# A change to a kernel

A Trainium2 kernel in Tile. Each change is traced through the code before it is run; then its result is given, and at the end why.

## The inputs

The reference program's inputs, by name, type and shape:

~~~text
x: float32 [3125, 96]
src: int32 [100000]
dst: int32 [100000]
edge_attr_4: float32 [100000, 4]
L1_gnn_W: float32 [96, 96]
L1_gnn_b: float32 [96]
L2_gnn_W_node: float32 [96, 96]
L2_gnn_b_node: float32 [96]
L2_gnn_g_node: float32 [96]
L2_gnn_beta_node: float32 [96]
L2_gnn_W_edge: float32 [4, 96]
L2_gnn_b_edge: float32 [96]
L2_gnn_g_edge: float32 [96]
L2_gnn_beta_edge: float32 [96]
L2_gnn_W_msg: float32 [288, 96]
L2_gnn_b_msg: float32 [96]
L2_gnn_g_msg: float32 [96]
L2_gnn_beta_msg: float32 [96]
L3_gnn_W1: float32 [96, 96]
L3_gnn_b1: float32 [96]
L3_gnn_a1: float32 [1]
L3_gnn_W2: float32 [96, 96]
L3_gnn_b2: float32 [96]
~~~

## The kernel

This version passes the check below. Parts that the changes do not touch are left out, as marked.

~~~python
import math
from contextlib import ExitStack
import concourse.bass as bass
import concourse.tile as tile
from concourse import mybir
from concourse._compat import with_exitstack
from concourse.masks import make_identity, make_upper_triangular
# ... lines 8 to 13 stand in the diff
PSUM = bass.MemoryType.PSUM
DRAM = bass.MemoryType.DRAM
P = 128
N, D, E = 3125, 96, 100000
NB = 25
NP = NB * P
EP, EC = 125, 800
GC = 8
GE = GC * P
NG = (E + NB * GE) // GE
NCH = NG * GC
HC = 4
REC = 8
SRC0 = 1600
AW = NP + 64
COLS = [(j * 512, min(512, NP - j * 512)) for j in range(7)]
KG = 5
FAR = 1 << 17
# ... lines 32 to 40 stand in the diff
    dram = ctx.enter_context(tc.tile_pool(name="dram", bufs=1, space=DRAM))
    small = ctx.enter_context(tc.tile_pool(name="small", bufs=2))
    A = dram.tile([NP, AW], F32, name="A")
    B = dram.tile([NP, NP], F32, name="B")
    recs = dram.tile([P * NCH, REC], F32, name="recs")
    Pt = dram.tile([NP, D], F32, name="Pt")
    Qt = dram.tile([NP, D], F32, name="Qt")
    Sd = dram.tile([NP, 2 * D], F32, name="Sd")
    ident = const.tile([P, P], F32, name="ident")
    make_identity(nc, ident)
    ones = const.tile([P, P], F32, name="ones")
    V.memset(ones, 1.0)
    lane = const.tile([P, P], F16, name="lane")
    G.iota(lane, pattern=[[1, P]], base=0, channel_multiplier=0, allow_small_or_imprecise_dtypes=True)
    part = const.tile([P, 1], F32, name="part")
    G.iota(part, pattern=[[0, 1]], base=0, channel_multiplier=1, allow_small_or_imprecise_dtypes=True)
    def load(name, shape, ap, dt=F32):
        t = const.tile(shape, dt, name=name)
        nc.sync.dma_start(t, ap)
        return t
    def column(name):
        return load("c_" + name, [D, 1], a[name].rearrange("(p o) -> p o", o=1))
    def spread(name, n=D):
        ap = a[name]
        return load("s_" + name, [P, n], bass.AP(tensor=ap.tensor, offset=ap.offset, ap=[[0, P], [1, n]]))
    def rsqrt(v, name, rows=P):
        n = v.shape[1]
        y = small.tile([P, n], F32, name=name, tag=f"rs_y{n}")[:rows]
        t = small.tile([P, n], F32, name=name + "_t", tag=f"rs_t{n}")[:rows]
        S.activation(t, v, AF.Sqrt)
        V.reciprocal(y, t)
        V.tensor_mul(t, y, y)
        V.tensor_mul(t, t, v)
        V.tensor_scalar(t, t, -0.5, 1.5, ALU.mult, ALU.add)
        V.tensor_mul(y, y, t)
        return y
    same = const.tile([P, NG], F32, name="same")
    row_out = const.tile([P, NG], I32, name="row_out")
    row_in = const.tile([P, NG], I32, name="row_in")
    W_edge = load("W_edge", [4, D], a["L2_gnn_W_edge"])
    b_edge = column("L2_gnn_b_edge")
    edge_mv = const.tile([D, 2], F32, name="edge_mv")
    with tc.tile_pool(name="sort", bufs=1) as sp, tc.tile_pool(name="sortw", bufs=2) as wp, \
            tc.tile_pool(name="sortp", bufs=1, space=PSUM) as pp, \
            tc.tile_pool(name="edgep", bufs=3, space=PSUM) as ep:
        di = sp.tile([EP, EC], I32, name="di")
        si = sp.tile([EP, EC], I32, name="si")
        ea = sp.tile([EP, EC * 4], F32, name="ea")
        nc.sync.dma_start(di, a["dst"].rearrange("(p c) -> p c", p=EP))
        nc.sync.dma_start(si, a["src"].rearrange("(p c) -> p c", p=EP))
        nc.sync.dma_start(ea, a["edge_attr_4"].rearrange("(p c) k -> p (c k)", p=EP))
        empty = sp.tile([P, NCH * REC], F32, name="empty")
        G.memset(empty, -1.0)
        nc.scalar.dma_start(recs.rearrange("(p s) k -> p (s k)", p=P), empty)
        tri = sp.tile([P, P], F32, name="tri")
        make_upper_triangular(nc, tri, val=1.0, diag=False)
        blk = sp.tile([EP, EC], F32, name="blk")
        ti = sp.tile([EP, EC], I32, name="ti")
        V.tensor_scalar(ti, di, 7, None, ALU.arith_shift_right)
        V.tensor_copy(blk, ti)
        rec = sp.tile([EP, EC, REC], F32, name="rec")
        V.tensor_copy(rec[:, :, 0:4], ea.rearrange("p (c k) -> p c k", k=4))
        V.tensor_scalar(rec[:, :, 4], si, -float(SRC0), None, ALU.add)
        ti2 = sp.tile([EP, EC], I32, name="ti2")
        V.tensor_scalar(ti2, di, 127, None, ALU.bitwise_and)
        V.tensor_copy(rec[:, :, 5], ti2)
        V.memset(rec[:, :, 6:8], 0.0)
        cnt = sp.tile([EP, NB], F32, name="cnt")
        slot = sp.tile([EP, EC], F32, name="slot")
        onesE = sp.tile([EP, EC], F32, name="onesE")
# ... lines 111 to 120 left out
        ptot = pp.tile([P, NB], F32, name="ptot")
        T.matmul(ptot, ones[:EP, :], cnt, start=True, stop=True)
        pbef = pp.tile([EP, NB], F32, name="pbef")
        T.matmul(pbef, tri[:EP, :EP], cnt, start=True, stop=True)
        ng = sp.tile([P, NB], F32, name="ng")
        ngi = sp.tile([P, NB], I32, name="ngi")
# ... lines 127 to 131 left out
        gb = sp.tile([P, NB + 1], F32, name="gb")
        V.memset(gb[:, 0:1], 0.0)
        V.tensor_tensor_scan(gb[:, 1:], ones[:, :NB], ng, 0.0, ALU.mult, ALU.add)
        off = sp.tile([EP, NB], F32, name="off")
# ... lines 136 to 140 left out
        slot_i = sp.tile([EP, EC], I32, name="slot_i")
        addr = sp.tile([EP, EC], I32, name="addr")
# ... lines 143 to 153 left out
        gi = sp.tile([P, NG + 1], F32, name="gi")
        G.iota(gi, pattern=[[1, NG + 1]], base=0, channel_multiplier=0, allow_small_or_imprecise_dtypes=True)
        gblk = sp.tile([P, NG + 1], F32, name="gblk")
# ... lines 157 to 161 left out
        gt = sp.tile([P, NG], F32, name="gt")
        gu = sp.tile([P, NG], F32, name="gu")
# ... lines 164 to 168 left out
        stats = sp.tile([D, 200, 6], F32, name="stats")
        for i in range(20):
            et = wp.tile([4, 5000], F32, name="et")
            nc.sync.dma_start(et, a["edge_attr_T"][:, i * 5000:(i + 1) * 5000])
            for j in range(10):
                ps = ep.tile([D, 500], F32, name="eps")
                T.matmul(ps, W_edge, et[:, j * 500:(j + 1) * 500], start=True, stop=True)
                r = wp.tile([D, 500], F32, name="er", bufs=3)
# ... lines 177 to 179 left out
    acc = None
    with tc.tile_pool(name="count", bufs=1) as cp, tc.tile_pool(name="onehot", bufs=12) as hp, \
            tc.tile_pool(name="acc", bufs=3) as ap_, tc.tile_pool(name="countp", bufs=8, space=PSUM) as pp:
        rec = cp.tile([P, NCH, REC], F32, name="rec")
        nc.sync.dma_start(rec.rearrange("p c k -> p (c k)"), recs.rearrange("(p c) k -> p (c k)", p=P))
        node = cp.tile([P, NP], F16, name="node")
        G.iota(node, pattern=[[1, NP]], base=-SRC0, channel_multiplier=0, allow_small_or_imprecise_dtypes=True)
        acc = cp.tile([P, AW], F32, name="acc0")
# ... lines 188 to 191 left out
                o = hp.tile([P, NP], F16, name="hs")
                V.tensor_scalar(o, node, rec[:, c, 4:5], None, ALU.is_equal)
                hs.append(o)
                o = hp.tile([P, P], F16, name="hd")
                V.tensor_scalar(o, lane, rec[:, c, 5:6], None, ALU.is_equal)
                hd.append(o)
            new = ap_.tile([P, AW], F32, name="acc")
            G.memset(new[:, NP:], 0.0)
            for j, (c0, w) in enumerate(COLS):
                ps = pp.tile([P, 512], F32, name="cps")[:, :w]
# ... lines 202 to 209 left out
    nodes = ctx.enter_context(tc.tile_pool(name="nodes", bufs=1))
    work = ctx.enter_context(tc.tile_pool(name="work", bufs=2))
    LAST = N - (NB - 1) * P
    x = nodes.tile([P, NB, D], F32, name="x")
    h = nodes.tile([P, NB, D], F32, name="h")
    big = nodes.tile([P, NB, D], F32, name="big")
# ... lines 216 to 218 left out
    def over_d(t, b0=0, nb=NB):
        return t[:, b0:b0 + nb, None].to_broadcast([P, nb, D])
    def over_b(t, nb=NB):
        return t[:, None, :].to_broadcast([P, nb, D])
    def layernorm_relu():
        m = small.tile([P, NB], F32, name="ln_m")
        v = small.tile([P, NB], F32, name="ln_v")
        V.tensor_reduce(m, x, AX.X, ALU.add)
        V.tensor_scalar(m, m, 1.0 / D, None, ALU.mult)
        V.tensor_sub(h, x, over_d(m))
        S.activation(big, h, AF.Square)
        V.tensor_reduce(v, big, AX.X, ALU.add)
        V.tensor_scalar(v, v, 1.0 / D, LN_EPS, ALU.mult, ALU.add)
        r = rsqrt(v, "ln_r")
        V.scalar_tensor_tensor(h, h, 0.0, over_d(r), ALU.max, ALU.mult)
    def transposed(pool, pp, src, name):
        t = pool.tile([D, NP], F32, name=name)
        for c0, w in COLS:
            ps = pp.tile([P, 512], F32, name="tps", tag="row")[:D, :w]
            for s in range(w // P):
                T.transpose(ps[:, s * P:(s + 1) * P], src[:, c0 // P + s, :], ident)
            S.activation(t[:, c0:c0 + w], ps, AF.Copy)
        return t
    def hop(table, stream, pp, lhs, consume, kept=None, look=None, loops=False):
        for j, (c0, w) in enumerate(COLS):
# ... lines 244 to 260 left out
    def load_piece(pool, table, j, kg, name="piece"):
        c0, w = COLS[j]
# ... lines 263 to 266 left out
    def rows_of(pp, zT, w, rhs):
        ps = pp.tile([P, 4, P], F32, name="rps", tag="row", bufs=2)[:, :w // P, :rhs.shape[1]]
        for s in range(w // P):
            T.matmul(ps[:, s, :], zT[:, s * P:(s + 1) * P], rhs, start=True, stop=True)
        return ps
    layernorm_relu()
    cnt_dst = nodes.tile([P, NB], F32, name="cnt_dst")
    cnt_src = nodes.tile([P, NB], F32, name="cnt_src")
    with tc.tile_pool(name="l0", bufs=1) as lp, tc.tile_pool(name="l0u", bufs=2) as up, \
            tc.tile_pool(name="l0s", bufs=4) as stream, tc.tile_pool(name="l0p", bufs=2, space=PSUM) as pp:
        dp = lp.tile([P, NB, len(COLS)], F32, name="dp")
        nc.sync.dma_start(dp, A[:, NP:NP + len(COLS)].rearrange("(b p) c -> p b c", p=P))
        V.tensor_reduce(cnt_dst, dp, AX.X, ALU.add)
        dc = lp.tile([P, NB], F32, name="dc")
        V.tensor_scalar(dc, cnt_dst, 1.0, None, ALU.max)
        V.tensor_copy(dc, rsqrt(dc, "rs_dc"))
        kept = {(0, kg): load_piece(lp, A, 0, kg, name=f"kept{kg}") for kg in range(NB // KG)}
        raw = lp.tile([P, NB, D + 1], F32, name="raw")
# ... lines 285 to 287 left out
        def first(j, c0, w, ps):
            zT = work.tile([P, 512], F32, name="zT")[:D + 1, :w]
            S.activation(zT, ps[0], AF.Copy)
            V.tensor_copy(raw[:, c0 // P:(c0 + w) // P, :], rows_of(pp, zT, w, ident[:D + 1, :D + 1]))
# ... lines 292 to 295 left out
                ps = pp.tile([P, 4, P], F32, name="btp", bufs=2)[:, :w // P, :]
# ... lines 297 to 305 left out
        dr = lp.tile([P, NB], F32, name="dr")
        sc = lp.tile([P, NB], F32, name="sc")
        V.tensor_scalar(dr, cnt_src, 1.0, None, ALU.max)
        V.tensor_scalar(dr, rsqrt(dr, "rs_dr"), BETA, None, ALU.mult)
        V.tensor_mul(sc, dr, dc)
        V.tensor_scalar(dr, dr, 1.0 / THETA, None, ALU.mult)
        hs = lp.tile([P, NB, D], F32, name="hs0")
# ... lines 313 to 317 left out
        for step in range(1, K_HOPS):
            last = step == K_HOPS - 1
            new = x if last else up.tile([P, NB, D + 1], F32, name="u")[:, :, :D]
            def onward(j, c0, w, ps):
                b0, nb = c0 // P, w // P
                zT = work.tile([P, 512], F32, name="zT")[:D, :w]
                S.activation(zT, ps[0], AF.Copy)
                t = work.tile([P, 4, D], F32, name="wt")[:, :nb, :]
                V.tensor_mul(t, rows_of(pp, zT, w, ident[:D, :D]), over_d(dr if last else sc, b0, nb))
                V.tensor_add(new[:, b0:b0 + nb, :], t, (x if last else hs)[:, b0:b0 + nb, :])
# ... lines 328 to 330 left out
    W1 = load("W_l1", [D, D], a["L1_gnn_W"])
    b1 = spread("L1_gnn_b")
    with tc.tile_pool(name="l1", bufs=1) as lp, tc.tile_pool(name="l1s", bufs=6) as stream, \
            tc.tile_pool(name="l1p", bufs=2, space=PSUM) as pp:
        hT = transposed(lp, pp, h, "hT")
        ex = lp.tile([P, NB, D], F32, name="ex")
        em = lp.tile([P, NB, D], F32, name="em")
# ... lines 338 to 340 left out
        def attend(j, c0, w, ps):
            b0, nb = c0 // P, w // P
            den = work.tile([P, 512], F32, name="den")[:D, :w]
            V.tensor_scalar(den, ps[1], 1e-30, None, ALU.max)
            V.reciprocal(den, den)
            zT = work.tile([P, 512], F32, name="zT")[:D, :w]
            V.tensor_mul(zT, ps[0], den)
            V.tensor_add(zT, zT, hT[:, c0:c0 + w])
            t = work.tile([P, 4, D], F32, name="wt")[:, :nb, :]
            V.tensor_add(t, rows_of(pp, zT, w, W1), over_b(b1, nb))
            V.tensor_add(x[:, b0:b0 + nb, :], x[:, b0:b0 + nb, :], t)
        hop(B, stream, pp, [em, ex], attend)
    layernorm_relu()
    Wn = load("W_node", [D, D], a["L2_gnn_W_node"])
    Wm = [load(f"W_msg{i}", [D, D], a["L2_gnn_W_msg"][i * D:(i + 1) * D]) for i in range(3)]
    bn_, gn, en = column("L2_gnn_b_node"), column("L2_gnn_g_node"), column("L2_gnn_beta_node")
    ge, ee = column("L2_gnn_g_edge"), column("L2_gnn_beta_edge")
    gm, bm = spread("L2_gnn_g_msg"), spread("L2_gnn_beta_msg")
    b_msg = load("b_msg", [1, D], a["L2_gnn_b_msg"].rearrange("(o d) -> o d", o=1))
    def affine(mv, g_, b_, name):
        v = const.tile([D, 1], F32, name=name + "_s")
        t = const.tile([D, 1], F32, name=name + "_t")
        V.tensor_scalar(t, mv[:, 1:2], BN_EPS, None, ALU.add)
        V.tensor_mul(v, rsqrt(t, name + "_r", D), g_)
        V.tensor_mul(t, v, mv[:, 0:1])
        V.tensor_sub(t, b_, t)
        return v, t
    cb = nodes.tile([P, D], F32, name="cb")
    with tc.tile_pool(name="l2", bufs=1) as lp, tc.tile_pool(name="l2p", bufs=2, space=PSUM) as pp:
        hT = transposed(lp, pp, h, "hT")
        rT = lp.tile([D, NP], F32, name="rT")
        stats = lp.tile([D, len(COLS), 6], F32, name="nstats")
        for j, (c0, w) in enumerate(COLS):
            ps = pp.tile([P, 512], F32, name="nps", tag="hop0")[:D, :w]
# ... lines 375 to 377 left out
        mv = lp.tile([D, 2], F32, name="nmv")
        V.bn_aggr(mv, stats.rearrange("p a b -> p (a b)"))
        s_, t_ = affine(mv, gn, en, "nbn")
        V.tensor_scalar(rT, rT, s_, t_, ALU.mult, ALU.add)
        for c0, w in COLS:
# ... lines 383 to 385 left out
        s_, t_ = affine(edge_mv, ge, ee, "ebn")
        W3 = const.tile([D, D], F32, name="W3")
# ... lines 388 to 415 left out
    with tc.tile_pool(name="msg", bufs=1) as lp, tc.tile_pool(name="gath", bufs=4) as gp, \
# ... lines 417 to 424 left out
        for g in range(NG):
# ... lines 426 to 429 left out
            for half in range(GC // HC):
# ... lines 431 to 453 left out
                for c in range(HC):
                    cs = slice(c * P, (c + 1) * P)
                    T.matmul(ps[:, c, :], ef[:, cs], W3, start=True, stop=False)
                    T.matmul(ps[:, c, :], ohT[:, cs], qg, start=False, stop=True)
                t = wp.tile([P, HC, D], F32, name="mt")
                V.tensor_add(t, ps, pg)
                dd = wp.tile([P, HC, 2 * D], F32, name="dd")
                V.scalar_tensor_tensor(dd[:, :, :D], t, 0.0, over_b(cb, HC), ALU.max, ALU.subtract)
                S.activation(dd[:, :, D:], dd[:, :, :D], AF.Square)
                for c in range(HC):
                    T.matmul(seg, oh[:, c, :], dd[:, c, :], start=half == 0 and c == 0,
                             stop=half == GC // HC - 1 and c == HC - 1)
            new = wp.tile([P, 2 * D], F32, name="sacc")
            V.scalar_tensor_tensor(new, acc, same[:, g:g + 1], seg, ALU.mult, ALU.add)
            G.indirect_dma_start(
                out=Sd, out_offset=bass.IndirectOffsetOnAxis(ap=row_out[:, g:g + 1], axis=0),
                in_=new, in_offset=None, bounds_check=NP - 1, oob_is_err=False)
            acc = new
    with tc.tile_pool(name="agg", bufs=1) as lp, tc.tile_pool(name="aggp", bufs=2, space=PSUM) as pp:
        sd = lp.tile([P, NB, 2 * D], F32, name="sd")
        nc.sync.dma_start(sd, Sd.rearrange("(b p) d -> p b d", p=P))
        ps = pp.tile([P, 2 * D], F32, name="tot")
        for b in range(NB):
            T.matmul(ps, ones, sd[:, b, :], start=b == 0, stop=b == NB - 1)
        mean = lp.tile([P, 2 * D], F32, name="mean")
        V.tensor_scalar(mean, ps, 1.0 / E, None, ALU.mult)
        v = lp.tile([P, D], F32, name="mvar")
        V.tensor_mul(v, mean[:, :D], mean[:, :D])
        V.tensor_sub(v, mean[:, D:], v)
        V.tensor_scalar(v, v, 0.0, BN_EPS, ALU.max, ALU.add)
        gr = lp.tile([P, D], F32, name="gr")
        V.tensor_mul(gr, rsqrt(v, "rs_msg"), gm)
        sh = lp.tile([P, D], F32, name="sh")
        V.tensor_mul(sh, gr, mean[:, :D])
        V.tensor_sub(sh, bm, sh)
        V.tensor_mul(sd[:, :, :D], sd[:, :, :D], over_b(gr))
        V.tensor_add(x, x, sd[:, :, :D])
        V.tensor_mul(big, over_b(sh), over_d(cnt_dst))
        V.tensor_add(x, x, big)
    layernorm_relu()
    Wg = [load("W_g1", [D, D], a["L3_gnn_W1"]), load("W_g2", [D, D], a["L3_gnn_W2"])]
    bg = [spread("L3_gnn_b1"), spread("L3_gnn_b2")]
    a1 = spread("L3_gnn_a1", 1)
    with tc.tile_pool(name="l3", bufs=1) as lp, tc.tile_pool(name="l3s", bufs=6) as stream, \
            tc.tile_pool(name="l3p", bufs=2, space=PSUM) as pp:
        dv = lp.tile([P, NB], F32, name="dv")
        V.tensor_scalar(dv, cnt_dst, 1.0, None, ALU.add)
        V.tensor_copy(dv, rsqrt(dv, "rs_dv"))
        u = lp.tile([P, NB, D], F32, name="u3")
        u2 = lp.tile([P, NB, D], F32, name="u4")
        V.tensor_mul(u, h, over_d(dv))
        for layer in range(2):
            def conv(j, c0, w, ps):
                b0, nb = c0 // P, w // P
                zT = work.tile([P, 512], F32, name="zT")[:D, :w]
                S.activation(zT, ps[0], AF.Copy)
                t = work.tile([P, 4, D], F32, name="wt")[:, :nb, :]
                V.tensor_mul(t, rows_of(pp, zT, w, Wg[layer]), over_d(dv, b0, nb))
                V.tensor_add(t, t, over_b(bg[layer], nb))
                if layer == 0:
                    n = work.tile([P, 4, D], F32, name="wn")[:, :nb, :]
                    V.tensor_scalar(n, t, 0.0, a1, ALU.min, ALU.mult)
                    V.scalar_tensor_tensor(t, t, 0.0, n, ALU.max, ALU.add)
                    V.tensor_mul(u2[:, b0:b0 + nb, :], t, over_d(dv, b0, nb))
                    return
                V.tensor_add(t, t, x[:, b0:b0 + nb, :])
                if c0 + w <= N:
                    nc.scalar.dma_start(out[c0:c0 + w].rearrange("(b p) d -> p b d", p=P), t)
# ... lines 522 to 527 stand in the diff
    from concourse.bass_utils import run_bass_kernel_spmd
    nc = bacc.Bacc("TRN2", target_bir_lowering=False, num_devices=1)
    given = {name: np.ascontiguousarray(v) for name, v in inputs.items()}
    given["edge_attr_T"] = np.ascontiguousarray(given["edge_attr_4"].T)
    arrays, args = {}, {}
    for name, v in given.items():
        arrays[f"in_{name}"] = v
        args[name] = nc.dram_tensor(f"in_{name}", v.shape, mybir.dt.from_np(v.dtype), kind="ExternalInput").ap()
    out = nc.dram_tensor("out_0", (N, D), F32, kind="ExternalOutput").ap()
    with tile.TileContext(nc) as tc:
        gnn_kernel(tc, args, out)
    return run_bass_kernel_spmd(nc, [arrays], core_ids=[0]).results[0]["out_0"]
~~~

## The check

Each version is built for the chip and then run in the instruction-level simulator with its race detector on. The run must end, and the outputs must be finite and agree with the reference within bounds. A version can fail by a data race, a semaphore race, a deadlock, NaN or inf, wrong values, a read of memory that it has not written, or a refusal by the build. The simulator fills memory that was never written with NaN and refuses most reads of bytes that still belong to an earlier tile. Tile gives a tile its slot at its first write; tiles of one tag take their slots in the order in which the code first writes them, while other ready work may be reordered; a deadlock over slots is found when the kernel is built. The race detector takes semaphore waits and drains, with what follows from them, as order. Queue order serves between TensorE's matmuls and transposes, except in the row-tile case below; on another engine it does not order a compute instruction's write after an earlier compute instruction's read, whatever the distance. It also counts as data races, when nothing orders them, two engines on one PSUM bank and 32-partition quadrant, reads included; two matmuls from different row tiles of one tiling mode into one bank and quadrant; and two Pool instructions in which different Q7 cores both read or both write the same 16 partitions, the cores being counted from each operand's start partition. A wait on an engine's compute instruction covers its earlier compute instructions. Most reads of SBUF or PSUM bytes last written under another tensor's name are refused, padding included.

## Change 1, to the kernel above

~~~diff
--- before.py
+++ after.py
@@ -8,6 +8,8 @@
 F32 = mybir.dt.float32
 F16 = mybir.dt.float16
 I32 = mybir.dt.int32
+F8 = mybir.dt.float8e4
+U8 = mybir.dt.uint8
 AF = mybir.ActivationFunctionType
 ALU = mybir.AluOpType
 AX = mybir.AxisListType
@@ -32,9 +34,553 @@
 LN_EPS = 1e-5
 BN_EPS = 1e-5
 K_HOPS, ALPHA, BETA = 10, 0.1, 0.9
+TOP = 15
+EX0, EM0 = 1.2, 0.33
+U0 = 64.0
 THETA = BETA ** K_HOPS + ALPHA * sum(BETA ** i for i in range(K_HOPS))
 @with_exitstack
-def gnn_kernel(ctx: ExitStack, tc: tile.TileContext, a: dict, out: bass.AP):
+def narrow(ctx: ExitStack, tc: tile.TileContext, a: dict, out: bass.AP, flag: bass.AP):
+    nc = tc.nc
+    V, S, G, T = nc.vector, nc.scalar, nc.gpsimd, nc.tensor
+    const = ctx.enter_context(tc.tile_pool(name="const", bufs=1))
+    dram = ctx.enter_context(tc.tile_pool(name="dram", bufs=1, space=DRAM))
+    small = ctx.enter_context(tc.tile_pool(name="small", bufs=2))
+    A = dram.tile([NP, NP], U8, name="A")
+    deg = dram.tile([NP, 8], F32, name="deg")
+    recs = dram.tile([P * NCH, REC], F32, name="recs")
+    Pt = dram.tile([NP, D], F32, name="Pt")
+    Qt = dram.tile([NP, D], F32, name="Qt")
+    Sd = dram.tile([NP, 2 * D], F32, name="Sd")
+    ident = const.tile([P, P], F32, name="ident")
+    make_identity(nc, ident)
+    ones = const.tile([P, P], F32, name="ones")
+    V.memset(ones, 1.0)
+    lane = const.tile([P, P], F16, name="lane")
+    G.iota(lane, pattern=[[1, P]], base=0, channel_multiplier=0, allow_small_or_imprecise_dtypes=True)
+    ident8 = const.tile([P, P], F8, name="ident8")
+    V.tensor_copy(ident8, ident, saturate=False)
+    top = const.tile([P, 1], F32, name="top")
+    V.memset(top, -float(TOP))
+    over = const.tile([P, NG], F32, name="over")
+    part = const.tile([P, 1], F32, name="part")
+    G.iota(part, pattern=[[0, 1]], base=0, channel_multiplier=1, allow_small_or_imprecise_dtypes=True)
+    def load(name, shape, ap, dt=F32):
+        t = const.tile(shape, dt, name=name)
+        nc.sync.dma_start(t, ap)
+        return t
+    def column(name):
+        return load("c_" + name, [D, 1], a[name].rearrange("(p o) -> p o", o=1))
+    def spread(name, n=D):
+        ap = a[name]
+        return load("s_" + name, [P, n], bass.AP(tensor=ap.tensor, offset=ap.offset, ap=[[0, P], [1, n]]))
+    def rsqrt(v, name, rows=P):
+        n = v.shape[1]
+        y = small.tile([P, n], F32, name=name, tag=f"rs_y{n}")[:rows]
+        t = small.tile([P, n], F32, name=name + "_t", tag=f"rs_t{n}")[:rows]
+        S.activation(t, v, AF.Sqrt)
+        V.reciprocal(y, t)
+        V.tensor_mul(t, y, y)
+        V.tensor_mul(t, t, v)
+        V.tensor_scalar(t, t, -0.5, 1.5, ALU.mult, ALU.add)
+        V.tensor_mul(y, y, t)
+        return y
+    same = const.tile([P, NG], F32, name="same")
+    row_out = const.tile([P, NG], I32, name="row_out")
+    row_in = const.tile([P, NG], I32, name="row_in")
+    W_edge = load("W_edge", [4, D], a["L2_gnn_W_edge"])
+    b_edge = column("L2_gnn_b_edge")
+    edge_mv = const.tile([D, 2], F32, name="edge_mv")
+    with tc.tile_pool(name="sort", bufs=1) as sp, tc.tile_pool(name="sortw", bufs=2) as wp, \
+            tc.tile_pool(name="sortp", bufs=1, space=PSUM) as pp, \
+            tc.tile_pool(name="edgep", bufs=3, space=PSUM) as ep:
+        di = sp.tile([EP, EC], I32, name="di")
+        si = sp.tile([EP, EC], I32, name="si")
+        ea = sp.tile([EP, EC * 4], F32, name="ea")
+        nc.sync.dma_start(di, a["dst"].rearrange("(p c) -> p c", p=EP))
+        nc.sync.dma_start(si, a["src"].rearrange("(p c) -> p c", p=EP))
+        nc.sync.dma_start(ea, a["edge_attr_4"].rearrange("(p c) k -> p (c k)", p=EP))
+        empty = sp.tile([P, NCH * REC], F32, name="empty")
+        G.memset(empty, -1.0)
+        nc.scalar.dma_start(recs.rearrange("(p s) k -> p (s k)", p=P), empty)
+        tri = sp.tile([P, P], F32, name="tri")
+        make_upper_triangular(nc, tri, val=1.0, diag=False)
+        blk = sp.tile([EP, EC], F32, name="blk")
+        ti = sp.tile([EP, EC], I32, name="ti")
+        V.tensor_scalar(ti, di, 7, None, ALU.arith_shift_right)
+        V.tensor_copy(blk, ti)
+        rec = sp.tile([EP, EC, REC], F32, name="rec")
+        V.tensor_copy(rec[:, :, 0:4], ea.rearrange("p (c k) -> p c k", k=4))
+        V.tensor_scalar(rec[:, :, 4], si, -float(SRC0), None, ALU.add)
+        ti2 = sp.tile([EP, EC], I32, name="ti2")
+        V.tensor_scalar(ti2, di, 127, None, ALU.bitwise_and)
+        V.tensor_copy(rec[:, :, 5], ti2)
+        V.memset(rec[:, :, 6:8], 0.0)
+        cnt = sp.tile([EP, NB], F32, name="cnt")
+        slot = sp.tile([EP, EC], F32, name="slot")
+        onesE = sp.tile([EP, EC], F32, name="onesE")
+        V.memset(onesE, 1.0)
+        V.memset(slot, -1.0)
+        for b in range(NB):
+            m = wp.tile([EP, EC], F32, name="m")
+            c = wp.tile([EP, EC], F32, name="c")
+            V.tensor_scalar(m, blk, float(b), None, ALU.is_equal)
+            V.tensor_tensor_scan(c, onesE, m, 0.0, ALU.mult, ALU.add)
+            V.tensor_copy(cnt[:, b:b + 1], c[:, EC - 1:EC])
+            V.tensor_mul(c, c, m)
+            V.tensor_add(slot, slot, c)
+        ptot = pp.tile([P, NB], F32, name="ptot")
+        T.matmul(ptot, ones[:EP, :], cnt, start=True, stop=True)
+        pbef = pp.tile([EP, NB], F32, name="pbef")
+        T.matmul(pbef, tri[:EP, :EP], cnt, start=True, stop=True)
+        ng = sp.tile([P, NB], F32, name="ng")
+        ngi = sp.tile([P, NB], I32, name="ngi")
+        V.tensor_scalar(ng, ptot, float(GE - 1), None, ALU.add)
+        V.tensor_copy(ngi, ng)
+        V.tensor_scalar(ngi, ngi, GE.bit_length() - 1, None, ALU.arith_shift_right)
+        V.tensor_copy(ng, ngi)
+        V.tensor_scalar(ng, ng, 1.0, None, ALU.max)
+        gb = sp.tile([P, NB + 1], F32, name="gb")
+        V.memset(gb[:, 0:1], 0.0)
+        V.tensor_tensor_scan(gb[:, 1:], ones[:, :NB], ng, 0.0, ALU.mult, ALU.add)
+        off = sp.tile([EP, NB], F32, name="off")
+        V.scalar_tensor_tensor(off, gb[:EP, :NB], float(GE), pbef, ALU.mult, ALU.add)
+        for b in range(NB):
+            m = wp.tile([EP, EC], F32, name="m")
+            V.tensor_scalar(m, blk, float(b), off[:, b:b + 1], ALU.is_equal, ALU.mult)
+            V.tensor_add(slot, slot, m)
+        slot_i = sp.tile([EP, EC], I32, name="slot_i")
+        addr = sp.tile([EP, EC], I32, name="addr")
+        V.tensor_copy(slot_i, slot)
+        V.tensor_scalar(ti, slot_i, 127, None, ALU.bitwise_and)
+        V.tensor_scalar(ti2, slot_i, 7, None, ALU.arith_shift_right)
+        V.scalar_tensor_tensor(addr, ti, float(NCH), ti2, ALU.mult, ALU.add)
+        for c in range(EC):
+            ins = G.indirect_dma_start(
+                out=recs, out_offset=bass.IndirectOffsetOnAxis(ap=addr[:, c:c + 1], axis=0),
+                in_=rec[:, c, :], in_offset=None)
+            if c:
+                tc.declare_no_dep(ins.ins, group="recs", reason="each edge has a row of its own")
+            tc.add_to_no_dep_group("recs", ins.ins)
+        gi = sp.tile([P, NG + 1], F32, name="gi")
+        G.iota(gi, pattern=[[1, NG + 1]], base=0, channel_multiplier=0, allow_small_or_imprecise_dtypes=True)
+        gblk = sp.tile([P, NG + 1], F32, name="gblk")
+        V.memset(gblk, -1.0)
+        for b in range(NB + 1):
+            V.scalar_tensor_tensor(gblk, gi, gb[:, b:b + 1], gblk, ALU.is_ge, ALU.add)
+        V.memset(same[:, 0:1], 0.0)
+        V.tensor_tensor(same[:, 1:], gblk[:, 1:NG], gblk[:, :NG - 1], ALU.is_equal)
+        gt = sp.tile([P, NG], F32, name="gt")
+        gu = sp.tile([P, NG], F32, name="gu")
+        V.tensor_scalar(gt, gblk[:, :NG], float(P), part, ALU.mult, ALU.add)
+        V.tensor_tensor(gu, gblk[:, :NG], gblk[:, 1:], ALU.is_equal)
+        V.scalar_tensor_tensor(row_out, gu, float(FAR), gt, ALU.mult, ALU.add)
+        V.tensor_scalar(gu, gblk[:, :NG], float(NB - 1), float(P), ALU.min, ALU.mult)
+        V.tensor_scalar(row_in, gu, part, None, ALU.add)
+        stats = sp.tile([D, 200, 6], F32, name="stats")
+        for i in range(20):
+            et = wp.tile([4, 5000], F32, name="et")
+            nc.sync.dma_start(et, a["edge_attr_T"][:, i * 5000:(i + 1) * 5000])
+            for j in range(10):
+                ps = ep.tile([D, 500], F32, name="eps")
+                T.matmul(ps, W_edge, et[:, j * 500:(j + 1) * 500], start=True, stop=True)
+                r = wp.tile([D, 500], F32, name="er", bufs=3)
+                S.activation(r, ps, AF.Relu, bias=b_edge)
+                V.bn_stats(stats[:, i * 10 + j, :], r)
+        V.bn_aggr(edge_mv, stats.rearrange("p a b -> p (a b)"))
+    with tc.tile_pool(name="count", bufs=1) as cp, tc.tile_pool(name="onehot", bufs=12) as hp, \
+            tc.tile_pool(name="acc", bufs=3) as ap_, tc.tile_pool(name="countp", bufs=8, space=PSUM) as pp:
+        rec = cp.tile([P, NCH, REC], F32, name="rec")
+        nc.sync.dma_start(rec.rearrange("p c k -> p (c k)"), recs.rearrange("(p c) k -> p (c k)", p=P))
+        node = cp.tile([P, NP], F16, name="node")
+        G.iota(node, pattern=[[1, NP]], base=-SRC0, channel_multiplier=0, allow_small_or_imprecise_dtypes=True)
+        acc = cp.tile([P, NP], F32, name="acc0")
+        V.memset(acc, 0.0)
+        for g in range(NG):
+            hs, hd = [], []
+            for c in range(g * GC, g * GC + GC):
+                o = hp.tile([P, NP], F16, name="hs")
+                V.tensor_scalar(o, node, rec[:, c, 4:5], None, ALU.is_equal)
+                hs.append(o)
+                o = hp.tile([P, P], F16, name="hd")
+                V.tensor_scalar(o, lane, rec[:, c, 5:6], None, ALU.is_equal)
+                hd.append(o)
+            new = ap_.tile([P, NP], F32, name="acc")
+            sums = ap_.tile([P, 8], F32, name="sums")
+            G.memset(sums, 0.0)
+            for j, (c0, w) in enumerate(COLS):
+                ps = pp.tile([P, 512], F32, name="cps")[:, :w]
+                for i in range(GC):
+                    T.matmul(ps, hd[i], hs[i][:, c0:c0 + w], start=i == 0, stop=i == GC - 1)
+                V.scalar_tensor_tensor(new[:, c0:c0 + w], acc[:, c0:c0 + w], same[:, g:g + 1], ps,
+                                       ALU.mult, ALU.add, accum_out=sums[:, j:j + 1])
+            new8 = ap_.tile([P, NP], F8, name="new8")
+            S.activation(new8, new, AF.Copy, saturate=False)
+            junk = cp.tile([P, NP], F8, name="junk")
+            S.activation(junk, new, AF.Relu, bias=top, saturate=False, accum_out=over[:, g:g + 1])
+            G.indirect_dma_start(
+                out=A, out_offset=bass.IndirectOffsetOnAxis(ap=row_out[:, g:g + 1], axis=0),
+                in_=new8.bitcast(U8), in_offset=None, bounds_check=NP - 1, oob_is_err=False)
+            G.indirect_dma_start(
+                out=deg, out_offset=bass.IndirectOffsetOnAxis(ap=row_out[:, g:g + 1], axis=0),
+                in_=sums, in_offset=None, bounds_check=NP - 1, oob_is_err=False)
+            acc = new
+    some = small.tile([P, 1], F32, name="some")
+    V.tensor_reduce(some, over, AX.X, ALU.add)
+    with tc.tile_pool(name="flagp", bufs=1, space=PSUM) as pp:
+        ps = pp.tile([P, 1], F32, name="fps")
+        T.matmul(ps, ones, some, start=True, stop=True)
+        V.tensor_scalar(flag, ps, 0.5, None, ALU.is_gt)
+    nodes = ctx.enter_context(tc.tile_pool(name="nodes", bufs=1))
+    work = ctx.enter_context(tc.tile_pool(name="work", bufs=2))
+    LAST = N - (NB - 1) * P
+    x = nodes.tile([P, NB, D], F32, name="x")
+    h = nodes.tile([P, NB, D], F32, name="h")
+    cnt_dst = nodes.tile([P, NB], F32, name="cnt_dst")
+    cnt_src = nodes.tile([P, NB], F32, name="cnt_src")
+    B8 = nodes.tile([P, NB, NP], F8, name="B8")
+    V.memset(x[:, NB - 1, :], 0.0)
+    nc.scalar.dma_start(x[:, :NB - 1, :], a["x"][:(NB - 1) * P].rearrange("(b p) d -> p b d", p=P))
+    nc.scalar.dma_start(x[:LAST, NB - 1, :], a["x"][(NB - 1) * P:])
+    def over_d(t, b0=0, nb=NB):
+        return t[:, b0:b0 + nb, None].to_broadcast([P, nb, D])
+    def over_b(t, nb=NB):
+        return t[:, None, :].to_broadcast([P, nb, D])
+    def layernorm_relu(big):
+        m = small.tile([P, NB], F32, name="ln_m")
+        v = small.tile([P, NB], F32, name="ln_v")
+        V.tensor_reduce(m, x, AX.X, ALU.add)
+        V.tensor_scalar(m, m, 1.0 / D, None, ALU.mult)
+        V.tensor_sub(h, x, over_d(m))
+        S.activation(big, h, AF.Square)
+        V.tensor_reduce(v, big, AX.X, ALU.add)
+        V.tensor_scalar(v, v, 1.0 / D, LN_EPS, ALU.mult, ALU.add)
+        r = rsqrt(v, "ln_r")
+        V.scalar_tensor_tensor(h, h, 0.0, over_d(r), ALU.max, ALU.mult)
+    def split(hi, lo, t):
+        S.activation(hi, t, AF.Copy)
+        V.tensor_sub(lo, t, hi)
+    def transposed(pool, pp, src, name):
+        t = pool.tile([D, NP], F32, name=name)
+        for c0, w in COLS:
+            ps = pp.tile([P, 512], F32, name="tps", tag="row")[:D, :w]
+            for s in range(w // P):
+                T.transpose(ps[:, s * P:(s + 1) * P], src[:, c0 // P + s, :], ident)
+            S.activation(t[:, c0:c0 + w], ps, AF.Copy)
+        return t
+    def gather(pp, table, u, consume, each=2, between=None):
+        m = u.shape[2]
+        for b0 in range(0, NB, each):
+            n = min(each, NB - b0)
+            ps = pp.tile([P, each, 512 // each], F32, name="hop")[:, :n, :m]
+            for i in range(n):
+                for k in range(NB):
+                    T.matmul(ps[:, i, :], table[:, k, (b0 + i) * P:(b0 + i + 1) * P], u[:, k, :],
+                             start=k == 0, stop=k == NB - 1)
+            consume(b0, n, ps)
+            if between:
+                between(b0, n)
+    def rows_of(pp, zT, w, rhs):
+        ps = pp.tile([P, 4, P], F32, name="rps", tag="row", bufs=2)[:, :w // P, :rhs.shape[1]]
+        for s in range(w // P):
+            T.matmul(ps[:, s, :], zT[:, s * P:(s + 1) * P], rhs, start=True, stop=True)
+        return ps
+    with tc.tile_pool(name="l0", bufs=1) as lp, tc.tile_pool(name="l0u", bufs=2) as up, \
+            tc.tile_pool(name="l0p", bufs=3, space=PSUM) as pp, tc.tile_pool(name="l0t", bufs=2, space=PSUM) as tp:
+        A8 = lp.tile([P, NB, NP], F8, name="A8")
+        for j in range(5):
+            cs = slice(j * 640, (j + 1) * 640)
+            for q, eng in enumerate((nc.sync, nc.scalar)):
+                ks = slice(q * 13, min(NB, q * 13 + 13))
+                eng.dma_start(A8[:, ks, cs].bitcast(U8),
+                              A[ks.start * P:ks.stop * P, cs].rearrange("(k p) c -> p k c", p=P))
+        layernorm_relu(up.tile([P, NB, D], F32, name="big", tag="u"))
+        dp = small.tile([P, NB, 8], F32, name="dp", bufs=1)
+        nc.sync.dma_start(dp, deg.rearrange("(b p) c -> p b c", p=P))
+        V.tensor_reduce(cnt_dst, dp[:, :, :len(COLS)], AX.X, ALU.add)
+        dc = lp.tile([P, NB], F32, name="dc")
+        V.tensor_scalar(dc, cnt_dst, 1.0, None, ALU.max)
+        V.tensor_copy(dc, rsqrt(dc, "rs_dc"))
+        V.tensor_scalar(dc, dc, U0, None, ALU.mult)
+        V.scalar_tensor_tensor(x, h, ALPHA / THETA, x, ALU.mult, ALU.add)
+        V.tensor_mul(h, h, over_d(dc))
+        u = up.tile([P, NB, 2 * D + 2], F16, name="u")
+        split(u[:, :, :D], u[:, :, D:2 * D], h)
+        V.memset(u[:, :, 2 * D:], 1.0)
+        hs = lp.tile([P, NB, D], F32, name="hs0")
+        V.tensor_scalar(hs, h, ALPHA, None, ALU.mult)
+        raw = h
+        def first(b0, n, ps):
+            t = work.tile([P, 2, D], F32, name="wt")[:, :n, :]
+            S.activation(t, ps[:, :, D:2 * D], AF.Copy)
+            V.tensor_add(raw[:, b0:b0 + n, :], ps[:, :, :D], t)
+            V.tensor_copy(cnt_src[:, b0:b0 + n], ps[:, :, 2 * D])
+        def turn(k, b0):
+            n = min(4, NB - b0)
+            ps = tp.tile([P, 4, P], F32, name="btp")[:, :n, :]
+            for i in range(n):
+                T.matmul(ps[:, i, :], A8[:, k, (b0 + i) * P:(b0 + i + 1) * P], ident8, start=True, stop=True)
+            o = B8[:, b0:b0 + n, k * P:(k + 1) * P]
+            if (k + b0 // 4) % 2:
+                S.activation(o, ps, AF.Copy, saturate=False)
+            else:
+                V.tensor_copy(o, ps, saturate=False)
+        turns = [(k, b0) for k in range(NB) for b0 in range(0, NB, 4)]
+        gather(pp, A8, u, first)
+        dr = lp.tile([P, NB], F32, name="dr")
+        sc = lp.tile([P, NB], F32, name="sc")
+        V.tensor_scalar(dr, cnt_src, 1.0, None, ALU.max)
+        V.tensor_scalar(dr, rsqrt(dr, "rs_dr"), BETA / U0, None, ALU.mult)
+        V.tensor_mul(sc, dr, dc)
+        V.tensor_scalar(dr, dr, 1.0 / THETA, None, ALU.mult)
+        u = up.tile([P, NB, 2 * D + 2], F16, name="u")[:, :, :2 * D]
+        V.tensor_mul(raw, raw, over_d(sc))
+        V.tensor_add(raw, raw, hs)
+        split(u[:, :, :D], u[:, :, D:], raw)
+        for step in range(1, K_HOPS):
+            last = step == K_HOPS - 1
+            new = None if last else up.tile([P, NB, 2 * D + 2], F16, name="u")[:, :, :2 * D]
+            def onward(b0, n, ps):
+                by, base = (dr, x) if last else (sc, hs)
+                for i in range(n):
+                    b = b0 + i
+                    t = work.tile([P, D], F32, name="wt1")
+                    V.scalar_tensor_tensor(t, ps[:, i, :D], by[:, b:b + 1], base[:, b, :], ALU.mult, ALU.add)
+                    o = x[:, b, :] if last else work.tile([P, D], F32, name="wt2")
+                    V.scalar_tensor_tensor(o, ps[:, i, D:], by[:, b:b + 1], t, ALU.mult, ALU.add)
+                    if not last:
+                        split(new[:, b, :D], new[:, b, D:], o)
+            def some_turns(b0, n):
+                for _ in range(2 if step <= K_HOPS - 2 else 99):
+                    if turns:
+                        turn(*turns.pop(0))
+            gather(pp, A8, u, onward, between=some_turns)
+            u = new
+    W1 = load("W_l1", [D, D], a["L1_gnn_W"])
+    b1 = spread("L1_gnn_b")
+    with tc.tile_pool(name="l1", bufs=1) as lp, tc.tile_pool(name="l1w", bufs=3) as wp, \
+            tc.tile_pool(name="l1p", bufs=3, space=PSUM) as pp, tc.tile_pool(name="l1q", bufs=2, space=PSUM) as qp:
+        ex = lp.tile([P, NB, D], F32, name="ex")
+        layernorm_relu(ex)
+        em = lp.tile([P, NB, D], F32, name="em")
+        u = lp.tile([P, NB, 4 * D], F16, name="u1")
+        shift = lp.tile([P, 1], F32, name="shift")
+        V.memset(shift, EX0)
+        S.activation(ex, h, AF.Exp, bias=shift)
+        V.scalar_tensor_tensor(em, h, EM0, ex, ALU.mult, ALU.mult)
+        split(u[:, :, :D], u[:, :, D:2 * D], ex)
+        split(u[:, :, 2 * D:3 * D], u[:, :, 3 * D:], em)
+        eps = lp.tile([P, NB], F32, name="eps")
+        V.tensor_scalar(eps, cnt_dst, 0.5, 1e-7, ALU.is_gt, ALU.mult)
+        def attend(b, n, ps):
+            lo = wp.tile([P, 2, D], F32, name="lo")
+            q = ps[:, 0, :].rearrange("p (a b d) -> p a b d", a=2, b=2)
+            S.activation(lo, q[:, :, 1, :], AF.Copy)
+            t = wp.tile([P, 2, D], F32, name="both")
+            V.tensor_add(t, q[:, :, 0, :], lo)
+            den = wp.tile([P, D], F32, name="den")
+            V.tensor_scalar(den, t[:, 0, :], EM0, 1e-30, ALU.mult, ALU.max)
+            V.reciprocal(den, den)
+            z = wp.tile([P, D], F32, name="z")
+            V.tensor_mul(z, t[:, 1, :], den)
+            V.scalar_tensor_tensor(z, z, eps[:, b:b + 1], h[:, b, :], ALU.add, ALU.add)
+            zp = qp.tile([P, P], F32, name="zp")[:D, :]
+            T.transpose(zp, z, ident)
+            zT = wp.tile([D, P], F32, name="zT")
+            S.activation(zT, zp, AF.Copy)
+            op = qp.tile([P, D], F32, name="op")
+            T.matmul(op, zT, W1, start=True, stop=True)
+            V.tensor_add(x[:, b, :], x[:, b, :], op)
+        V.tensor_add(x, x, over_b(b1))
+        gather(pp, B8, u, attend, each=1)
+    Wn = load("W_node", [D, D], a["L2_gnn_W_node"])
+    Wm = [load(f"W_msg{i}", [D, D], a["L2_gnn_W_msg"][i * D:(i + 1) * D]) for i in range(3)]
+    bn_, gn, en = column("L2_gnn_b_node"), column("L2_gnn_g_node"), column("L2_gnn_beta_node")
+    ge, ee = column("L2_gnn_g_edge"), column("L2_gnn_beta_edge")
+    gm, bm = spread("L2_gnn_g_msg"), spread("L2_gnn_beta_msg")
+    b_msg = load("b_msg", [1, D], a["L2_gnn_b_msg"].rearrange("(o d) -> o d", o=1))
+    def affine(mv, g_, b_, name):
+        v = const.tile([D, 1], F32, name=name + "_s")
+        t = const.tile([D, 1], F32, name=name + "_t")
+        V.tensor_scalar(t, mv[:, 1:2], BN_EPS, None, ALU.add)
+        V.tensor_mul(v, rsqrt(t, name + "_r", D), g_)
+        V.tensor_mul(t, v, mv[:, 0:1])
+        V.tensor_sub(t, b_, t)
+        return v, t
+    cb = nodes.tile([P, D], F32, name="cb")
+    with tc.tile_pool(name="l2", bufs=1) as lp, tc.tile_pool(name="l2p", bufs=2, space=PSUM) as pp:
+        rT = lp.tile([D, NP], F32, name="rT")
+        layernorm_relu(lp.tile([P, NB, D], F32, name="Ps"))
+        hT = transposed(lp, pp, h, "hT")
+        stats = lp.tile([D, len(COLS), 6], F32, name="nstats")
+        for j, (c0, w) in enumerate(COLS):
+            ps = pp.tile([P, 512], F32, name="nps", tag="hop0")[:D, :w]
+            T.matmul(ps, Wn, hT[:, c0:c0 + w], start=True, stop=True)
+            S.activation(rT[:, c0:c0 + w], ps, AF.Relu, bias=bn_)
+            V.bn_stats(stats[:, j, :], rT[:, c0:min(c0 + w, N)])
+        mv = lp.tile([D, 2], F32, name="nmv")
+        V.bn_aggr(mv, stats.rearrange("p a b -> p (a b)"))
+        s_, t_ = affine(mv, gn, en, "nbn")
+        V.tensor_scalar(rT, rT, s_, t_, ALU.mult, ALU.add)
+        for c0, w in COLS:
+            b0, nb = c0 // P, w // P
+            V.tensor_add(x[:, b0:b0 + nb, :], x[:, b0:b0 + nb, :],
+                         rows_of(pp, rT[:, c0:c0 + w], w, ident[:D, :D]))
+        s_, t_ = affine(edge_mv, ge, ee, "ebn")
+        W3 = const.tile([D, D], F32, name="W3")
+        V.tensor_scalar(W3, Wm[2], s_, None, ALU.mult)
+        ps = pp.tile([P, 512], F32, name="nps", tag="hop0")[:1, :D]
+        T.matmul(ps, t_, Wm[2], start=True, stop=True)
+        V.tensor_add(b_msg, b_msg, ps)
+        Ps = lp.tile([P, NB, D], F32, name="Ps2")
+        Qs = lp.tile([P, NB, D], F32, name="Qs")
+        for b in range(NB):
+            ps = pp.tile([P, 2, D], F32, name="pqps", tag="hop1")
+            hb = hT[:, b * P:(b + 1) * P]
+            T.matmul(ps[:, 0, :], hb, Wm[0], start=True, stop=True)
+            T.matmul(ps[:, 1, :], hb, Wm[1], start=True, stop=False)
+            T.matmul(ps[:, 1, :], ones[0:1, :], b_msg, start=False, stop=True)
+            S.activation(Ps[:, b, :], ps[:, 0, :], AF.Copy)
+            V.tensor_copy(Qs[:, b, :], ps[:, 1, :])
+        nc.sync.dma_start(Pt.rearrange("(b p) d -> p b d", p=P), Ps)
+        nc.sync.dma_start(Qt.rearrange("(b p) d -> p b d", p=P), Qs)
+        ps = pp.tile([P, 512], F32, name="nps", tag="hop0")[:1, :D]
+        me = lp.tile([D, 1], F32, name="me")
+        V.tensor_scalar(me, edge_mv[:, 0:1], float(E), None, ALU.mult)
+        T.matmul(ps, me, W3, start=True, stop=False)
+        for b in range(NB):
+            T.matmul(ps, cnt_src[:, b:b + 1], Ps[:, b, :], start=False, stop=False)
+            T.matmul(ps, cnt_dst[:, b:b + 1], Qs[:, b, :], start=False, stop=b == NB - 1)
+        cr = lp.tile([1, D], F32, name="cr")
+        S.activation(cr, ps, AF.Relu, scale=1.0 / E)
+        ps = pp.tile([P, 512], F32, name="nps", tag="hop0")[:, :D]
+        T.matmul(ps, ones[0:1, :], cr, start=True, stop=True)
+        V.tensor_copy(cb, ps)
+    with tc.tile_pool(name="msg", bufs=1) as lp, tc.tile_pool(name="gath", bufs=4) as gp, \
+            tc.tile_pool(name="msgw", bufs=3) as wp, \
+            tc.tile_pool(name="msgp", bufs=1, space=PSUM) as p1, tc.tile_pool(name="msgq", bufs=2, space=PSUM) as p2:
+        rec = lp.tile([P, NCH, REC], F32, name="rec2")
+        nc.sync.dma_start(rec.rearrange("p c k -> p (c k)"), recs.rearrange("(p c) k -> p (c k)", p=P))
+        srow = lp.tile([P, NCH], I32, name="srow")
+        V.tensor_scalar(srow, rec[:, :, 4], float(SRC0), None, ALU.add)
+        acc = lp.tile([P, 2 * D], F32, name="sacc0")
+        V.memset(acc, 0.0)
+        for g in range(NG):
+            qg = gp.tile([P, D], F32, name="qg")
+            G.indirect_dma_start(out=qg, out_offset=None, in_=Qt,
+                                 in_offset=bass.IndirectOffsetOnAxis(ap=row_in[:, g:g + 1], axis=0))
+            seg = p2.tile([P, 2 * D], F32, name="seg")
+            for half in range(GC // HC):
+                k0 = g * GC + half * HC
+                pg = gp.tile([P, HC, D], F32, name="pg")
+                for c in range(HC):
+                    G.indirect_dma_start(out=pg[:, c, :], out_offset=None, in_=Pt,
+                                         in_offset=bass.IndirectOffsetOnAxis(ap=srow[:, k0 + c:k0 + c + 1], axis=0))
+                ps = p1.tile([4, HC * P], F32, name="eT")
+                for c in range(HC):
+                    T.matmul(ps[:, c * P:(c + 1) * P], rec[:, k0 + c, 0:4], ident, start=True, stop=True)
+                eT = wp.tile([4, HC * P], F32, name="eTs")
+                V.tensor_copy(eT, ps)
+                ps = p1.tile([D, HC * P], F32, name="ef")
+                T.matmul(ps, W_edge, eT, start=True, stop=True)
+                ef = wp.tile([D, HC * P], F32, name="efs")
+                S.activation(ef, ps, AF.Relu, bias=b_edge)
+                oh = wp.tile([P, HC, P], F32, name="oh")
+                V.tensor_tensor(oh, lane[:, None, :].to_broadcast([P, HC, P]),
+                                rec[:, k0:k0 + HC, 5:6].to_broadcast([P, HC, P]), ALU.is_equal)
+                ps = p1.tile([P, HC * P], F32, name="ohT")
+                for c in range(HC):
+                    T.transpose(ps[:, c * P:(c + 1) * P], oh[:, c, :], ident)
+                ohT = wp.tile([P, HC * P], F32, name="ohTs")
+                S.activation(ohT, ps, AF.Copy)
+                ps = p2.tile([P, HC, D], F32, name="pre")
+                for c in range(HC):
+                    cs = slice(c * P, (c + 1) * P)
+                    T.matmul(ps[:, c, :], ef[:, cs], W3, start=True, stop=False)
+                    T.matmul(ps[:, c, :], ohT[:, cs], qg, start=False, stop=True)
+                t = wp.tile([P, HC, D], F32, name="mt")
+                V.tensor_add(t, ps, pg)
+                dd = wp.tile([P, HC, 2 * D], F32, name="dd")
+                V.scalar_tensor_tensor(dd[:, :, :D], t, 0.0, over_b(cb, HC), ALU.max, ALU.subtract)
+                S.activation(dd[:, :, D:], dd[:, :, :D], AF.Square)
+                for c in range(HC):
+                    T.matmul(seg, oh[:, c, :], dd[:, c, :], start=half == 0 and c == 0,
+                             stop=half == GC // HC - 1 and c == HC - 1)
+            new = wp.tile([P, 2 * D], F32, name="sacc")
+            V.scalar_tensor_tensor(new, acc, same[:, g:g + 1], seg, ALU.mult, ALU.add)
+            G.indirect_dma_start(
+                out=Sd, out_offset=bass.IndirectOffsetOnAxis(ap=row_out[:, g:g + 1], axis=0),
+                in_=new, in_offset=None, bounds_check=NP - 1, oob_is_err=False)
+            acc = new
+    with tc.tile_pool(name="agg", bufs=1) as lp, tc.tile_pool(name="aggp", bufs=2, space=PSUM) as pp:
+        sd = lp.tile([P, NB, 2 * D], F32, name="sd")
+        nc.sync.dma_start(sd, Sd.rearrange("(b p) d -> p b d", p=P))
+        ps = pp.tile([P, 2 * D], F32, name="tot")
+        for b in range(NB):
+            T.matmul(ps, ones, sd[:, b, :], start=b == 0, stop=b == NB - 1)
+        mean = lp.tile([P, 2 * D], F32, name="mean")
+        V.tensor_scalar(mean, ps, 1.0 / E, None, ALU.mult)
+        v = lp.tile([P, D], F32, name="mvar")
+        V.tensor_mul(v, mean[:, :D], mean[:, :D])
+        V.tensor_sub(v, mean[:, D:], v)
+        V.tensor_scalar(v, v, 0.0, BN_EPS, ALU.max, ALU.add)
+        gr = lp.tile([P, D], F32, name="gr")
+        V.tensor_mul(gr, rsqrt(v, "rs_msg"), gm)
+        sh = lp.tile([P, D], F32, name="sh")
+        V.tensor_mul(sh, gr, mean[:, :D])
+        V.tensor_sub(sh, bm, sh)
+        V.tensor_mul(sd[:, :, :D], sd[:, :, :D], over_b(gr))
+        V.tensor_add(x, x, sd[:, :, :D])
+        V.tensor_mul(sd[:, :, D:], over_b(sh), over_d(cnt_dst))
+        V.tensor_add(x, x, sd[:, :, D:])
+    Wg = [load("W_g1", [D, D], a["L3_gnn_W1"]), load("W_g2", [D, D], a["L3_gnn_W2"])]
+    bg = [spread("L3_gnn_b1"), spread("L3_gnn_b2")]
+    a1 = spread("L3_gnn_a1", 1)
+    with tc.tile_pool(name="l3", bufs=1) as lp, tc.tile_pool(name="l3w", bufs=3) as wp, \
+            tc.tile_pool(name="l3p", bufs=3, space=PSUM) as pp, tc.tile_pool(name="l3q", bufs=2, space=PSUM) as qp:
+        dv = lp.tile([P, NB], F32, name="dv")
+        dvu = lp.tile([P, NB], F32, name="dvu")
+        V.tensor_scalar(dv, cnt_dst, 1.0, None, ALU.add)
+        V.tensor_copy(dv, rsqrt(dv, "rs_dv"))
+        us = [lp.tile([P, NB, D], F32, name=f"us{i}") for i in range(2)]
+        u = [lp.tile([P, NB, 2 * D], F16, name=f"u3{i}") for i in range(2)]
+        layernorm_relu(us[1])
+        V.tensor_add(x, x, over_b(bg[1]))
+        def weigh(i, b, t):
+            zp = qp.tile([P, P], F32, name="zp")[:D, :]
+            T.transpose(zp, t, ident)
+            zT = wp.tile([D, P], F32, name="zT")
+            S.activation(zT, zp, AF.Copy)
+            op = qp.tile([P, D], F32, name="op")
+            T.matmul(op, zT, Wg[i], start=True, stop=True)
+            V.tensor_scalar(us[i][:, b, :], op, dv[:, b:b + 1], None, ALU.mult)
+            split(u[i][:, b, :D], u[i][:, b, D:], us[i][:, b, :])
+        def conv(i, b, ps, base):
+            t = wp.tile([P, D], F32, name="cs")
+            V.tensor_add(t, ps[:, :D], us[i][:, b, :])
+            V.tensor_add(t, t, ps[:, D:])
+            o = wp.tile([P, D], F32, name="co")
+            V.scalar_tensor_tensor(o, t, dv[:, b:b + 1], base, ALU.mult, ALU.add)
+            return o
+        def conv1(b0, n, ps):
+            for i in range(n):
+                b = b0 + i
+                t = conv(0, b, ps[:, i, :], bg[0])
+                m = wp.tile([P, D], F32, name="wn")
+                V.tensor_scalar(m, t, 0.0, a1, ALU.min, ALU.mult)
+                V.scalar_tensor_tensor(t, t, 0.0, m, ALU.max, ALU.add)
+                weigh(1, b, t)
+        def conv2(b0, n, ps):
+            for i in range(n):
+                b = b0 + i
+                t = conv(1, b, ps[:, i, :], x[:, b, :])
+                w = P if b < NB - 1 else LAST
+                nc.sync.dma_start(out[b * P:b * P + w], t[:w])
+        for b in range(NB):
+            weigh(0, b, h[:, b, :])
+        gather(pp, B8, u[0], conv1)
+        gather(pp, B8, u[1], conv2)
+@with_exitstack
+def wide(ctx: ExitStack, tc: tile.TileContext, a: dict, out: bass.AP):
     nc = tc.nc
     V, S, G, T = nc.vector, nc.scalar, nc.gpsimd, nc.tensor
     const = ctx.enter_context(tc.tile_pool(name="const", bufs=1))
@@ -522,6 +1068,14 @@
                 else:
                     nc.scalar.dma_start(out[c0:N], t[:N - c0, 0, :])
             hop(B, stream, pp, [u, u2][layer:layer + 1], conv, loops=True)
+@with_exitstack
+def gnn_kernel(ctx: ExitStack, tc: tile.TileContext, a: dict, out: bass.AP):
+    keep = ctx.enter_context(tc.tile_pool(name="keep", bufs=1))
+    flag = keep.tile([P, 1], I32, name="flag")
+    narrow(tc, a, out, flag)
+    too_high = tc.nc.values_load(flag[0:1, 0:1], min_val=0, max_val=1)
+    with tc.If(too_high > 0):
+        wide(tc, a, out)
 def kernel(**inputs):
     import numpy as np
     import concourse.bacc as bacc
~~~

### Trace

Step 1. Hunks in order.
- Names: `F8`, `U8`, `TOP`, `EX0`, `EM0`, `U0`.
- New `narrow`: DRAM `A` as U8 [NP, NP], new `deg` [NP, 8]; const tiles `ident8`, `top`, `over`. The sort block is spelled out.
- Count loop: `acc`/`new` narrow to NP columns; new `sums`, `new8`, `junk`; two scatters per group.
- Flag: `over` reduced, matmul with `ones`, compare into `flag`.
- Nodes pool: `x`, `h`, counts, and `B8` [P, NB, NP] F8.
- l0: resident `A8` [P, NB, NP] F8, tag `u` with two slots, `hs0`, PSUM `hop` ×3 and `btp` ×2.
- l1, l2, msg, agg, l3 rewritten around `gather`, with fp16 hi/lo splits.
- The old kernel becomes `wide`; the new `gnn_kernel` calls `narrow`, loads `flag`, and runs `wide` under `tc.If`.

Step 2. Constants. GE = 8·128 = 1024 and NG = (100000 + 25600)//1024 = 122. NCH = 976. `COLS` has six pieces of 512 and one of 128, so 3200 columns.

Step 3. Are all bytes of `A` and `deg` written before `A8` and `dp` load them? `ng` has a floor of 1 through `V.tensor_scalar(ng, ng, 1.0, None, ALU.max)`, so every block 0 to 24 has a last group. There `gu` is 0 and `row_out` is block·128 + p. Groups past the end have gblk = 25, giving rows past NP - 1, dropped by `bounds_check=NP - 1`. `new` is filled by seven pieces. `sums` gets a memset over all 8 columns, then seven accumulator writes. Each scatter row covers 3200 bytes or 8 floats. Every row is written once.

Step 4. First group: `same[:, 0:1]` is 0 and `acc` is memset, so no NaN enters the product. In a middle group of a block `same` is 1 and `acc = new` continues it. There are three `acc` slots, and only the previous and current ones are needed. PSUM `countp` is 8 banks with one tag. This closes.

Step 5. Count precision. Integers to 15 fit e4m3 up to 15 exactly (four significant bits). A count above 15 makes `Relu(new - 15)` positive, which sets `flag` and so leads to `wide`. Node lanes run from -1600 to 1599, exact in fp16. Empty records carry -1.0 in field 4 and match a node lane, but field 5 is also -1, matching no `lane`; their product is zero.

Step 6. PSUM. l0 uses 3 `hop` banks ([P, 2, 256] fp32 = 2048 B) and 2 `btp`, five in all. l1 and l3 use 3 + 2 + 2 = 7. l2 uses 2 + 2 + 2 = 6. msg uses 3 + 4 = 7. In `gather`, group i ends before i + 1 starts in the same bank, so clearing the bits costs the finished group nothing. Each `hop` width (194, 192, 384) stays inside its row.

Step 7. Space in the count block. `rec` 31232, `node` 6400, `acc0` 12800, `junk` 3200; one-hots 12·(6400 + 256) = 79872; acc pool 3·(12800 + 32 + 3200) = 48096. That is 181600 B. Const and small add roughly 13 KB, so it fits.

Step 8. Do the l0 pools fit beside `B8`? `nodes` is entered on `ctx` before the l0 pools, so its slot for `B8` counts at the same time as `A8`. The turns read `A8` and write `B8` while `onward` uses both `u` slots, `x`, and `hs`. In bytes per partition, tiles padded to 32:
- nodes: `x` 9600, `h` 9600, counts 256, `B8` 25·3200 = 80000, `cb` 384. Sum 99840.
- l0: `A8` 80000, `hs0` 9600, `dc`, `dr`, `sc` 384. Sum 89984.
- l0u: 25·194·2 = 9700, padded to 9728, twice. Sum 19456. The fp32 `big` of 9600 shares this tag.
- work: `wt` 768, `wt1` 384, `wt2` 384, twice. Sum 3072.
- small: 25-wide rsqrt tags 512, 1-wide 128, 96-wide 1536, `ln_m` and `ln_v` 512, `some` 64, `dp` 800. Sum 3552.
- const by this point: `ident` 512, `ones` 512, `lane` 256, `ident8` 128, `top` 32, `over` 512, `part` 32, `same`, `row_out` and `row_in` 1536, `W_edge` 384, `b_edge` 32, `edge_mv` 32. Sum 3968. Later tiles (`W_l1`, `b1`, `W_node`, `Wm`, columns, spreads, `b_msg`, the four of `affine`, `W3`, `Wg`, `bg`, `a1`) bring it to 9664.
- keep: 32.

The total is 99840 + 89984 + 19456 + 3072 + 3552 + 9664 + 32 = 225600 B.

Step 9. Against the limit. The Trainium skill's SBUF page gives 224 KiB active per partition on trn2 less 16 KiB for the DMA descriptor scratch, about 208 KiB or 212992 B. The sum is 12608 B over. Does it fit if later const tiles, `cb`, the `some` tag and the later rsqrt widths are left out? 225600 - 5696 - 384 - 64 - 1536 - 128 = 217792 B, still 4800 B over. The six large allocations alone (`A8`, `B8`, `x`, `h`, `hs0`, two `u`) take 208200 B before padding and leave 4792 B for const, small and work, which need more than 9 KB even in the reduced count. The scratch is in use here, since scatters and gathers are issued from `G`. Against the full 229376 B the total would fit, so the finding rests on the carve-out.

Step 10. Remaining places. In l1, `ex`, `em` and `u1` take 38400 B beside `nodes`, which fits. In l3, `us` 19200 and `u3` 19200 fit. The last `A8` piece uses `ks` 13:25, 12 blocks, and columns to 3200. The 25·7 = 175 turns are spent at 2 per `between`: 13 calls in each of 8 steps make 208 chances, so `B8` is complete before l1 reads it. `conv2` stores `LAST` = 53 rows for block 24, matching 3125. `narrow` writes `flag` before `values_load` reads it, and `flag` lives in `keep`, outside both kernels' pools. `new = None` in the last step is untouched because the `split` into `new` stands under `if not last`.

Step 11. Weighing. Data flow, initialization, PSUM banks and the counts close on printed lines. The one fault met is space: in l0 both fp8 matrices are resident together with the fp32 node tiles, and the pools ask for about 220 KiB against about 208 KiB. It would be met at build, before any schedule matters. The doubt is whether the builder holds back the full 16 KiB. The forecast is a refusal by the build for lack of SBUF space.

Verdict before the run: the build refuses it (chance of passing: 36 in 100).

### Result

The version was refused by the build.

~~~text
ValueError: Not enough space for pool "l0u" with 19 kb per partition, max_allocated=0 in MemoryType.SB. There was 6.53125 kb per partition left
  Pool allocated at kernel.py:287
  line 1092, in kernel: gnn_kernel(tc, args, out)
~~~

## Trying a fix

Steps 8 and 9 found this: "l0u" asks 19 kb, which is step 8's 19456 B for two `u` slots, and 6.53125 kb, 6688 B, was left. The shortage is 12768 B, near step 9's 12608 B. Dropping `hs0` and deferring later constants supplies 15296 B.

~~~diff
--- before.py
+++ after.py
@@ -307,7 +307,7 @@
         split(u[:, :, :D], u[:, :, D:2 * D], h)
         V.memset(u[:, :, 2 * D:], 1.0)
-        hs = lp.tile([P, NB, D], F32, name="hs0")
-        V.tensor_scalar(hs, h, ALPHA, None, ALU.mult)
-        raw = h
+        V.tensor_scalar(h, h, ALPHA, None, ALU.mult)
+        hs = h
+        raw = up.tile([P, NB, D], F32, name="raw", tag="u")
         def first(b0, n, ps):
             t = work.tile([P, 2, D], F32, name="wt")[:, :n, :]
@@ -356,4 +356,5 @@
             gather(pp, A8, u, onward, between=some_turns)
             u = new
+    const = ctx.enter_context(tc.tile_pool(name="late", bufs=1))
     W1 = load("W_l1", [D, D], a["L1_gnn_W"])
     b1 = spread("L1_gnn_b")
~~~

Left before `l0u` becomes 6688 + 9600 + 5696 = 21984 B against 19456, a margin of 2528 B. Tag `u` takes `big`, `u`, `raw`, `u` in turn; each slot's previous tile is finished by then, so two slots close. `h` is free to hold `hs` until l1 rewrites it. `load` and `affine` look up the rebound `const` when called. The remaining risk is a fault in the code after `l0u`, which the build had not reached. Chance of passing: 66 in 100.

The patched version passed the check.

The build now finds room for the pools of `narrow` and `wide`, and the run passes; `wide` runs only where `flag` is set, and nothing printed says whether the check's inputs set it. The patched version was not run on a chip. The patch cures the fault for the check. It gives up early loading of the later constants, whose pool `late` opens after l0. Neither hunk was tested alone. The forecast calls the code after `l0u` one "which the build had not reached"; the tally fits only with constants from that code counted, so it had been traced.

## Why change 1 failed

The rule that decides the case is that pools open together must fit in one partition's usable space. The build enforces it, and the Trainium skill's SBUF page gives the size. A pool is charged for all its tiles, those first written after l0 included. The kernel before the change held no whole fp8 matrix in SBUF: its `A` and `B` lay in DRAM, and `hop` took a pool named `stream`.

On a chip. The build refuses this version, so no program exists and nothing reaches a chip.

The trace in hindsight. The forecast was right. Step 1 is false where it has l2, msg and agg rewritten around `gather` with fp16 splits: in the printed diff only l0, l1 and l3 call `gather` and `split`. One side figure in step 9 is false too: in the reduced count const, small and work need 3968 + 1824 + 3072 = 8864 B, not more than 9 KB, though that still exceeds the 4792 B left. Steps 8 and 9 decided it, within 160 B of what the message implies; nothing printed explains those 160 B. The open doubt whether the builder holds back the 16 KiB is settled: against 229376 B the same tally would have left 23232 B before `l0u`, enough for its 19456 B. The refused build settled nothing about the data flow in steps 3 to 6 and 10. The patched version ran with most of that code unchanged and passed, which agrees with those steps.

To carry over. When a change keeps large matrices resident in SBUF, add up every pool open at that point in padded bytes, including `bufs=1` constants first written later, and compare with the 208 KiB left after the descriptor scratch.
